# A change to a kernel

A Trainium2 kernel in Tile for eight cores. Each change is traced through the code before it is run; then its result is given, and at the end why.

## The kernel

This version passes the check below.

~~~python
import numpy as np
import concourse.bass as bass
import concourse.tile as tile
from concourse import mybir
from concourse.masks import make_identity
AF = mybir.ActivationFunctionType
OP = mybir.AluOpType
F32 = mybir.dt.float32
BF = mybir.dt.bfloat16
D = 128
FF = 512
NE = 8
NT = 4
NH = 16
HD = 8
SCALE = float(1.0 / np.sqrt(HD))
def input_shard_spec():
    return {"L0_attn_x": (("core_a", "core_b", "hbm"), None, None)}
def kernel(tc, ins, outs):
    nc = tc.nc
    out = outs[0]
    x_in = ins["L0_attn_x"]
    pools = []
    def pool(name, bufs, **kw):
        cm = tc.tile_pool(name=name, bufs=bufs, **kw)
        pools.append(cm)
        return cm.__enter__()
    nc.scalar.preload_act_table_set("natural_log_exp_and_others")
    cst = pool("cst", 1)
    wk = pool("wk", 3)
    ppool = pool("pp", 1)
    psS = pool("psS", 1, space=bass.MemoryType.PSUM)
    psH = pool("psH", 2, space=bass.MemoryType.PSUM)
    psY = pool("psY", 2, space=bass.MemoryType.PSUM)
    x_sb = cst.tile([128, NT, D], BF, name="x_sb")
    nc.sync.dma_start(out=x_sb[:], in_=x_in[0].rearrange("(t p) d -> p t d", p=128))
    W1r = cst.tile([128, NE + 1, FF], BF, name="W1r")
    W2s = cst.tile([128, NE + 1, 4, D], BF, name="W2s")
    wqkvg = cst.tile([128, 400], BF, name="wqkvg")
    w1 = ins["L0_ffn_W1"]
    w2 = ins["L0_ffn_W2"]
    nc.scalar.dma_start(out=wqkvg[:, 384:392], in_=ins["L0_ffn_Wg"][:, :])
    for g in range(4):
        nc.sync.dma_start(out=W1r[:, 2 * g:2 * g + 2, :], in_=w1[2 * g:2 * g + 2].rearrange("e d f -> d e f"))
        nc.scalar.dma_start(out=W2s[:, 2 * g:2 * g + 2, :, :],
                            in_=w2[2 * g:2 * g + 2].rearrange("e (p j) d -> p e j d", j=4))
    nc.sync.dma_start(out=W1r[:, NE, :], in_=ins["L0_ffn_Ws1"][:, :])
    nc.scalar.dma_start(out=W2s[:, NE, :, :], in_=ins["L0_ffn_Ws2"].rearrange("(p j) d -> p j d", j=4))
    nc.sync.dma_start(out=wqkvg[:, 0:128], in_=ins["L0_attn_Wq"][:, :])
    nc.sync.dma_start(out=wqkvg[:, 128:256], in_=ins["L0_attn_Wk"][:, :])
    nc.sync.dma_start(out=wqkvg[:, 256:384], in_=ins["L0_attn_Wv"][:, :])
    Wo = cst.tile([128, D], BF, name="Wo")
    nc.sync.dma_start(out=Wo[:], in_=ins["L0_attn_Wo"][:, :])
    brow = cst.tile([1, NE + 1, 128, 4], BF, name="brow")
    bqkv = cst.tile([1, 384], BF, name="bqkv")
    b2p = cst.tile([128, D], BF, name="b2p")
    bo_bc = cst.tile([128, D], BF, name="bo_bc")
    nc.gpsimd.dma_start(out=brow[:, 0:NE], in_=ins["L0_ffn_b1"].rearrange("(o e) (p j) -> o e p j", o=1, j=4))
    nc.gpsimd.dma_start(out=brow[:, NE], in_=ins["L0_ffn_bs1"].rearrange("(o p j) -> o p j", o=1, j=4))
    nc.gpsimd.memset(b2p[:], 0.0)
    nc.gpsimd.dma_start(out=bqkv[:, 0:128], in_=ins["L0_attn_bq"].rearrange("(o d) -> o d", o=1))
    nc.gpsimd.dma_start(out=bqkv[:, 128:256], in_=ins["L0_attn_bk"].rearrange("(o d) -> o d", o=1))
    nc.gpsimd.dma_start(out=bqkv[:, 256:384], in_=ins["L0_attn_bv"].rearrange("(o d) -> o d", o=1))
    nc.gpsimd.dma_start(out=b2p[0:NE, :], in_=ins["L0_ffn_b2"][:, :])
    nc.gpsimd.dma_start(out=b2p[NE:NE + 1, :], in_=ins["L0_ffn_bs2"].rearrange("(o d) -> o d", o=1))
    nc.gpsimd.dma_start(out=bo_bc[:], in_=ins["L0_attn_bo"].rearrange("(o d) -> o d", o=1).broadcast_to([128, D]))
    ident = cst.tile([128, 128], BF, name="ident")
    make_identity(nc, ident[:])
    cen = cst.tile([128, 128], BF, name="cen")
    nc.vector.tensor_copy(cen[:], ident[:])
    nc.vector.memset(cen[0:1, :], -1.0)
    nc.vector.memset(cen[0:1, 0:1], 0.0)
    eps = cst.tile([128, 1], F32, name="eps")
    nc.vector.memset(eps[:], 1e-5)
    xn = [[cst.tile([128, D], BF, name=f"xn{s}_{i}") for i in range(NT)] for s in range(3)]
    ct = [[cst.tile([128, D], BF, name=f"ct{s}_{i}") for i in range(NT)] for s in range(2)]
    for s in range(3):
        for i in range(NT):
            nc.gpsimd.memset(xn[s][i][:, 0:1], 1.0)
    for s in range(2):
        for i in range(NT):
            nc.gpsimd.memset(ct[s][i][:], 0.0)
            nc.gpsimd.memset(ct[s][i][:, NE:NE + 1], 1.0)
    vaug = [cst.tile([128, NH, HD + 1], BF, name=f"va{i}") for i in range(NT)]
    for i in range(NT):
        nc.gpsimd.memset(vaug[i][:, :, HD:HD + 1], 1.0)
    W1p = cst.tile([128, NE + 1, 4, 128], BF, name="W1p")
    wc = cst.tile([128, 392], BF, name="wc")
    for k, e in enumerate(list(range(NE + 1))):
        ps = psH.tile([128, 512], F32, name="h")
        nc.tensor.matmul(ps[:], lhsT=cen[:], rhs=W1r[:, e, :], start=True, stop=True)
        nc.scalar.copy(out=W1p[:, e, :, :], in_=ps[:].rearrange("q (p j) -> q j p", j=4))
        nc.gpsimd.tensor_copy(W1p[0:1, e, :, :], brow[:, e].rearrange("o p j -> o j p"))
    ps = psH.tile([128, 512], F32, name="h")
    nc.tensor.matmul(ps[:, 0:392], lhsT=cen[:], rhs=wqkvg[:, 0:392], start=True, stop=True)
    nc.scalar.copy(out=wc[:], in_=ps[:, 0:392])
    nc.gpsimd.tensor_copy(wc[0:1, 0:384], bqkv[:])
    wqm = cst.tile([128, 4, 4, 4, HD], BF, name="wqm")
    nc.gpsimd.memset(wqm[:], 0.0)
    for m in range(4):
        nc.gpsimd.tensor_copy(wqm[:, m, :, m, :], wc[:, 0:128].rearrange("p (j m d) -> p j m d", j=4, m=4)[:, :, m, :])
    def layernorm_T(xt, s, i):
        st = wk.tile([128, 6], F32, name="st")
        nc.vector.bn_stats(out=st[:], in_=xt)
        mv = wk.tile([128, 2], F32, name="mv")
        nc.vector.bn_aggr(out=mv[:], in_=st[:])
        rs = wk.tile([128, 1], F32, name="rs")
        nc.scalar.activation(rs[:], mv[:, 1:2], AF.Ln, bias=eps[:], scale=1.0)
        nc.scalar.activation(rs[:], rs[:], AF.Exp, scale=-0.5)
        n = xn[s][i]
        nc.vector.tensor_scalar(out=n[:, 1:D], in0=xt[:, 1:D], scalar1=mv[:, 0:1], scalar2=rs[:],
                                op0=OP.subtract, op1=OP.mult)
        tp = psY.tile([128, 128], BF, name="tp")
        nc.tensor.transpose(tp[:], n[:], ident[:])
        xT = wk.tile([128, 128], BF, name=f"xT{s}", bufs=4)
        nc.vector.tensor_copy(xT[:], tp[:])
        return xT
    def ffn(xT, xt, s, i, acc_out, act_set, bg):
        lg = psY.tile([128, 128], F32, name="tp")
        nc.tensor.matmul(lg[:, 0:NE], lhsT=xT[:], rhs=wc[:, 384:392], start=True, stop=True)
        mx = wk.tile([128, 8], F32, name="mx")
        nc.vector.max(out=mx[:], in_=lg[:, 0:NE])
        nm = wk.tile([128, 1], F32, name="nm")
        nc.vector.tensor_scalar_mul(nm[:], mx[:, 0:1], -1.0)
        ex = wk.tile([128, NE], F32, name="ex")
        nc.scalar.activation(ex[:], lg[:, 0:NE], AF.Exp, bias=nm[:])
        ce = wk.tile([128, NE], F32, name="ce")
        den = wk.tile([128, 1], F32, name="den")
        nc.vector.scalar_tensor_tensor(out=ce[:], in0=lg[:, 0:NE], scalar=mx[:, 1:2], in1=ex[:],
                                       op0=OP.is_ge, op1=OP.mult, accum_out=den[:])
        rd = wk.tile([128, 1], F32, name="rd")
        nc.vector.reciprocal(rd[:], den[:])
        ch = wk.tile([128, NE], F32, name="ch")
        nc.vector.tensor_scalar(out=ch[:], in0=ce[:], scalar1=rd[:], scalar2=0.5, op0=OP.mult, op1=OP.mult)
        cti = ct[s][i]
        nc.vector.tensor_scalar(out=cti[:, 0:NE], in0=ce[:], scalar1=rd[:], scalar2=None, op0=OP.mult)
        tp = psY.tile([128, 128], BF, name="tp")
        nc.tensor.transpose(tp[:], cti[:], ident[:])
        ctT = wk.tile([128, 128], BF, name="ctT")
        nc.vector.tensor_copy(ctT[:], tp[:])
        acc = xt
        for k in range(NE + 1):
            for f in bg.get(k, ()):
                f()
            h = psH.tile([128, 4, 128], F32, name="h")
            for j in range(4):
                nc.tensor.matmul(h[:, j, :], lhsT=W1p[:, k, j, :], rhs=xT[:], start=True, stop=True)
            hs = wk.tile([128, 4, 128], BF, name="hs")
            if k in act_set:
                nc.scalar.activation(hs[:], h[:], AF.Relu)
            else:
                nc.vector.tensor_scalar_max(hs[:], h[:], 0.0)
            y = psY.tile([128, 128], F32, name="tp")
            for j in range(4):
                nc.tensor.matmul(y[:], lhsT=hs[:, j, :], rhs=W2s[:, k, j, :], start=(j == 0),
                                 stop=(j == 3 and k < NE))
            if k == NE:
                nc.tensor.matmul(y[:], lhsT=ctT[:], rhs=b2p[:], start=False, stop=True)
                a2 = acc_out
                sc = 0.5
            else:
                a2t = wk.tile([128, 128], F32, name="acc")
                a2 = a2t[:]
                sc = ch[:, k:k + 1]
            nc.vector.scalar_tensor_tensor(out=a2, in0=y[:], scalar=sc, in1=acc, op0=OP.mult, op1=OP.add)
            acc = a2
    KT = [None] * NT
    QM = [None] * NT
    def qkv(xT, i):
        q = psH.tile([128, 4, 128], F32, name="h")
        for m in range(4):
            nc.tensor.matmul(q[:, m, :], lhsT=wqm[:, m].rearrange("p j m d -> p (j m d)"), rhs=xT[:], start=True, stop=True)
        qs = cst.tile([128, 4, 128], BF, name=f"qs{i}")
        nc.vector.tensor_copy(qs[:], q[:])
        kv = psH.tile([128, 4, 128], F32, name="h")
        nc.tensor.matmul(kv[:, 0, :], lhsT=wc[:, 128:256], rhs=xT[:], start=True, stop=True)
        nc.tensor.matmul(kv[:, 1, :], lhsT=xT[:], rhs=wc[:, 256:384], start=True, stop=True)
        ks = cst.tile([128, 128], BF, name=f"ks{i}")
        nc.vector.tensor_copy(ks[:], kv[:, 0, :])
        nc.vector.tensor_copy(vaug[i][:, :, 0:HD], kv[:, 1, :].rearrange("p (h d) -> p h d", d=HD))
        QM[i] = qs
        KT[i] = ks
    PT = {}
    def unit(ki, qi):
        S = psS.tile([128, 4, 4, 128], F32, name="S")
        for j in range(4):
            nc.tensor.matmul(S[:, j], lhsT=KT[ki][32 * j:32 * j + 32, :], rhs=QM[qi][32 * j:32 * j + 32, :, :],
                             start=True, stop=True)
        P = ppool.tile([128, 4, 4, 128], BF, name=f"P{ki}{qi}")
        for u in range(2):
            nc.scalar.activation(P[:, 2 * u:2 * u + 2], S[:, 2 * u:2 * u + 2], AF.Exp, scale=SCALE)
        PT[ki, qi] = P
    def av(qi):
        cxt = psY.tile([128, NH, HD + 1], F32, name="tp")
        cx = cxt[:]
        for ki in range(NT):
            P = PT[ki, qi]
            for h in range(NH):
                nc.tensor.matmul(cx[:, h, :], lhsT=P[:, h // 4, h % 4, :], rhs=vaug[ki][:, h, :],
                                 start=(ki == 0 and h == 0), stop=(ki == NT - 1), skip_group_check=True)
        return cx
    def attn_out(cx, x1b, qi):
        r = wk.tile([128, NH], F32, name="r")
        nc.vector.reciprocal(r[:], cx[:, :, HD])
        cn = wk.tile([128, NH, HD], BF, name="cn")
        nc.vector.tensor_tensor(out=cn[:], in0=cx[:, :, 0:HD], in1=r[:].unsqueeze(2).broadcast_to([128, NH, HD]), op=OP.mult)
        tp = psY.tile([128, 128], BF, name="tp")
        nc.tensor.transpose(tp[:], cn[:].rearrange("p h d -> p (h d)"), ident[:])
        cT = wk.tile([128, 128], BF, name="cT")
        nc.vector.tensor_copy(cT[:], tp[:])
        o = psY.tile([128, 128], F32, name="tp")
        nc.tensor.matmul(o[:], lhsT=cT[:], rhs=Wo[:], start=True, stop=True)
        x2 = cst.tile([128, 128], F32, name=f"x2_{qi}")
        nc.vector.tensor_tensor(out=x2[:], in0=o[:], in1=x1b, op=OP.add)
        return x2
    x1 = []
    x1b = []
    x2s = {}
    fin = cst.tile([128, NT, D], BF, name="fin")
    def stage1(i, act, bg):
        xT = layernorm_T(x_sb[:, i, :], 0, i)
        x1t = cst.tile([128, 128], F32, name=f"x1_{i}")
        ffn(xT, x_sb[:, i, :], 0, i, x1t[:], act, bg)
        xb = cst.tile([128, 128], F32, name=f"x1b_{i}")
        nc.gpsimd.tensor_tensor(out=xb[:], in0=x1t[:], in1=bo_bc[:], op=OP.add)
        x1.append(x1t)
        x1b.append(xb)
        xT = layernorm_T(x1t[:], 1, i)
        qkv(xT, i)
    def stage3(i, act, bg):
        x2 = x2s[i]
        xT = layernorm_T(x2[:], 2, i)
        ffn(xT, x2[:], 1, i, fin[:, i, :], act, bg)
    def U(k, q):
        return lambda: unit(k, q)
    def A(q):
        def go():
            x2s[q] = attn_out(av(q), x1b[q][:], q)
        return go
    stage1(0, [0, 2, 4, 6, 8], {})
    stage1(1, [0, 2, 4, 6, 8], {2: [U(0, 0)]})
    stage1(2, [1, 4, 7], {1: [U(1, 0)], 3: [U(0, 1)], 6: [U(1, 1)]})
    stage1(3, [3, 6], {1: [U(2, 0)], 2: [U(2, 1)], 4: [U(0, 2)], 6: [U(1, 2)], 8: [U(2, 2)]})
    U(3, 0)()
    A(0)()
    U(3, 1)()
    stage3(0, [3, 6], {1: [U(3, 2)], 2: [A(1)], 4: [U(0, 3)], 6: [U(1, 3)], 7: [A(2)], 8: [U(2, 3)]})
    stage3(1, [1, 4, 7], {1: [U(3, 3)], 4: [A(3)]})
    stage3(2, [0, 2, 4, 6, 8], {})
    stage3(3, [0, 2, 4, 6, 8], {})
    every = cst.tile([128, 8, NT * D], BF, name="every")
    with tc.collective(replica_groups=[list(range(8))], shared_outs=[every[:]], sems=1) as cc:
        (recv,) = cc.sems
        cc.remote_dma_broadcast_einops(every[:], fin[:].rearrange("p t d -> p (t d)"), remote_sem=recv, repeat="R p f -> S p R f")
        cc.wait_inc(recv, 16, acquire=[every[:]])
    nc.sync.dma_start(out=out.rearrange("r (t p) d -> p r t d", p=128), in_=every[:].rearrange("p r (t d) -> p r t d", t=NT))
    for cm in reversed(pools):
        cm.__exit__(None, None, None)
~~~

## The check

Each version is built for the chip and then run in the instruction-level simulator with its race detector on. The run must end, and the outputs must be finite and agree with the reference within bounds. A version can fail by a data race, a semaphore race, a deadlock, NaN or inf, wrong values, a read of memory that it has not written, or a refusal by the build. The simulator fills memory that was never written with NaN and refuses most reads of bytes that still belong to an earlier tile. Tile gives a tile its slot at its first write; tiles of one tag take their slots in the order in which the code first writes them, while other ready work may be reordered; a deadlock over slots is found when the kernel is built. The race detector takes semaphore waits and drains, with what follows from them, as order. Queue order serves between TensorE's matmuls and transposes, except in the row-tile case below; on another engine it does not order a compute instruction's write after an earlier compute instruction's read, whatever the distance. It also counts as data races, when nothing orders them, two engines on one PSUM bank and 32-partition quadrant, reads included; two matmuls from different row tiles of one tiling mode into one bank and quadrant; and two Pool instructions in which different Q7 cores both read or both write the same 16 partitions, the cores being counted from each operand's start partition. A wait on an engine's compute instruction covers its earlier compute instructions. Most reads of SBUF or PSUM bytes last written under another tensor's name are refused, padding included.

## Change 1, to the kernel above

~~~diff
--- before.py
+++ after.py
@@ -8,12 +8,124 @@
 F32 = mybir.dt.float32
 BF = mybir.dt.bfloat16
 D = 128
+D1 = D - 1
 FF = 512
 NE = 8
 NT = 4
 NH = 16
 HD = 8
 SCALE = float(1.0 / np.sqrt(HD))
+class Task:
+    __slots__ = ("name", "engs", "deps", "emit", "banks", "free", "prio", "nd", "succ", "ready", "end", "eng", "where", "idx", "low")
+    def __init__(self, name, engs, deps, emit, banks=None, free=(), low=0.0):
+        self.name, self.engs, self.deps, self.emit = name, engs, deps, emit
+        self.banks, self.free, self.low = banks, free, low
+class Planner:
+    HOP = 200.0
+    def __init__(self):
+        self.tasks = {}
+        self.fixed = {}
+    def arrive(self, name, t):
+        self.fixed[name] = t
+    def add(self, name, engs, deps, emit, **kw):
+        assert name not in self.tasks, name
+        t = Task(name, engs, list(deps), emit, **kw)
+        t.idx = len(self.tasks)
+        self.tasks[name] = t
+    def plan(self, start):
+        T = self.tasks
+        for t in T.values():
+            t.succ, t.nd, t.ready, t.end = [], 0, 0.0, None
+        for t in T.values():
+            for d in t.deps:
+                if d in self.fixed:
+                    t.ready = max(t.ready, self.fixed[d])
+                else:
+                    T[d].succ.append(t)
+                    t.nd += 1
+        order = []
+        indeg = {n: t.nd for n, t in T.items()}
+        q = [t for t in T.values() if t.nd == 0]
+        while q:
+            t = q.pop()
+            order.append(t)
+            for u in t.succ:
+                indeg[u.name] -= 1
+                if indeg[u.name] == 0:
+                    q.append(u)
+        assert len(order) == len(T), [n for n in T if indeg[n]]
+        for t in reversed(order):
+            t.prio = min(t.engs.values()) + max([u.prio + self.HOP for u in t.succ], default=0.0)
+        free_at = dict(start)
+        bank_free = [0.0] * 8
+        holders = {}
+        avail = [t for t in T.values() if t.nd == 0]
+        out = []
+        now = 0.0
+        done = 0
+        while done < len(T):
+            best = None
+            for e in free_at:
+                if free_at[e] > now:
+                    continue
+                cand = None
+                for t in avail:
+                    if e not in t.engs or self.rdy(t, e) > now:
+                        continue
+                    key = (-(t.prio - t.low), t.idx)
+                    if cand is not None and key > cand[0]:
+                        continue
+                    w = self.place(t, bank_free, now) if t.banks else ()
+                    if w is None:
+                        continue
+                    cand = (key, t, w)
+                if cand is not None:
+                    best = (e, cand[1], cand[2])
+                    break
+            if best is None:
+                nxt = [v for v in free_at.values() if v > now]
+                nxt += [r for t in avail for e in t.engs for r in (self.rdy(t, e),) if r > now]
+                nxt += [b for b in bank_free if now < b < 1e17]
+                assert nxt, ("stuck", now, [t.name for t in avail])
+                now = min(nxt)
+                continue
+            e, t, w = best
+            avail.remove(t)
+            t.eng, t.where = e, w
+            t.end = now + t.engs[e]
+            free_at[e] = t.end
+            out.append((now, len(out), t, e, w))
+            for b in w:
+                bank_free[b] = 1e18
+            if w:
+                holders[t.name] = w
+            for f in t.free:
+                nm, part = f if isinstance(f, tuple) else (f, None)
+                for b in (holders[nm] if part is None else holders[nm][2 * part:2 * part + 2]):
+                    bank_free[b] = t.end + self.HOP
+            done += 1
+            for u in t.succ:
+                u.nd -= 1
+                if u.nd == 0:
+                    avail.append(u)
+        self.makespan = max(t.end for t in T.values())
+        return out
+    def rdy(self, t, e):
+        r = t.ready
+        for d in t.deps:
+            if d in self.fixed:
+                continue
+            p = self.tasks[d]
+            r = max(r, p.end + (self.HOP if p.eng != e else (0.0 if e == "PE" else 5.0)))
+        return r
+    @staticmethod
+    def place(t, bank_free, now):
+        if t.banks == "S":
+            return (0, 1, 2, 3) if all(bank_free[b] <= now for b in range(4)) else None
+        for b in ((4, 5, 6, 7, 0, 1, 2, 3) if t.banks == "any" else (4, 5, 6, 7)):
+            if bank_free[b] <= now:
+                return (b,)
+        return None
 def input_shard_spec():
     return {"L0_attn_x": (("core_a", "core_b", "hbm"), None, None)}
 def kernel(tc, ins, outs):
@@ -29,230 +141,354 @@
     cst = pool("cst", 1)
     wk = pool("wk", 3)
     ppool = pool("pp", 1)
-    psS = pool("psS", 1, space=bass.MemoryType.PSUM)
-    psH = pool("psH", 2, space=bass.MemoryType.PSUM)
-    psY = pool("psY", 2, space=bass.MemoryType.PSUM)
+    psum = pool("psum", 1, space=bass.MemoryType.PSUM)
     x_sb = cst.tile([128, NT, D], BF, name="x_sb")
-    nc.sync.dma_start(out=x_sb[:], in_=x_in[0].rearrange("(t p) d -> p t d", p=128))
     W1r = cst.tile([128, NE + 1, FF], BF, name="W1r")
+    W1p = cst.tile([128, NE + 1, FF], BF, name="W1p")
     W2s = cst.tile([128, NE + 1, 4, D], BF, name="W2s")
-    wqkvg = cst.tile([128, 400], BF, name="wqkvg")
+    wr = cst.tile([128, 400], BF, name="wr")
+    wc = cst.tile([128, 392], BF, name="wc")
+    Wo = cst.tile([128, D], BF, name="Wo")
+    b2p = cst.tile([128, D], BF, name="b2p")
+    bo_bc = cst.tile([128, D], BF, name="bo_bc")
     w1 = ins["L0_ffn_W1"]
     w2 = ins["L0_ffn_W2"]
-    nc.scalar.dma_start(out=wqkvg[:, 384:392], in_=ins["L0_ffn_Wg"][:, :])
-    for g in range(4):
-        nc.sync.dma_start(out=W1r[:, 2 * g:2 * g + 2, :], in_=w1[2 * g:2 * g + 2].rearrange("e d f -> d e f"))
-        nc.scalar.dma_start(out=W2s[:, 2 * g:2 * g + 2, :, :],
-                            in_=w2[2 * g:2 * g + 2].rearrange("e (p j) d -> p e j d", j=4))
-    nc.sync.dma_start(out=W1r[:, NE, :], in_=ins["L0_ffn_Ws1"][:, :])
+    def ld2(eng, lo, hi):
+        eng.dma_start(out=W2s[:, lo:hi, :, :], in_=w2[lo:hi].rearrange("e (p j) d -> p e j d", j=4))
+    nc.sync.dma_start(out=x_sb[:], in_=x_in[0].rearrange("(p t) d -> p t d", t=NT))
+    nc.scalar.dma_start(out=W1r[:, NE, :], in_=ins["L0_ffn_Ws1"][:, :])
+    nc.sync.dma_start(out=wr[:, 384:392], in_=ins["L0_ffn_Wg"][:, :])
+    nc.scalar.dma_start(out=W1r[:, 0:2, :], in_=w1[0:2].rearrange("e d f -> d e f"))
+    nc.sync.dma_start(out=W1p[D1:D, 0:NE, :], in_=ins["L0_ffn_b1"].rearrange("(o e) f -> o e f", o=1))
+    nc.sync.dma_start(out=W1p[D1:D, NE, :], in_=ins["L0_ffn_bs1"].rearrange("(o f) -> o f", o=1))
     nc.scalar.dma_start(out=W2s[:, NE, :, :], in_=ins["L0_ffn_Ws2"].rearrange("(p j) d -> p j d", j=4))
-    nc.sync.dma_start(out=wqkvg[:, 0:128], in_=ins["L0_attn_Wq"][:, :])
-    nc.sync.dma_start(out=wqkvg[:, 128:256], in_=ins["L0_attn_Wk"][:, :])
-    nc.sync.dma_start(out=wqkvg[:, 256:384], in_=ins["L0_attn_Wv"][:, :])
-    Wo = cst.tile([128, D], BF, name="Wo")
-    nc.sync.dma_start(out=Wo[:], in_=ins["L0_attn_Wo"][:, :])
-    brow = cst.tile([1, NE + 1, 128, 4], BF, name="brow")
-    bqkv = cst.tile([1, 384], BF, name="bqkv")
-    b2p = cst.tile([128, D], BF, name="b2p")
-    bo_bc = cst.tile([128, D], BF, name="bo_bc")
-    nc.gpsimd.dma_start(out=brow[:, 0:NE], in_=ins["L0_ffn_b1"].rearrange("(o e) (p j) -> o e p j", o=1, j=4))
-    nc.gpsimd.dma_start(out=brow[:, NE], in_=ins["L0_ffn_bs1"].rearrange("(o p j) -> o p j", o=1, j=4))
-    nc.gpsimd.memset(b2p[:], 0.0)
-    nc.gpsimd.dma_start(out=bqkv[:, 0:128], in_=ins["L0_attn_bq"].rearrange("(o d) -> o d", o=1))
-    nc.gpsimd.dma_start(out=bqkv[:, 128:256], in_=ins["L0_attn_bk"].rearrange("(o d) -> o d", o=1))
-    nc.gpsimd.dma_start(out=bqkv[:, 256:384], in_=ins["L0_attn_bv"].rearrange("(o d) -> o d", o=1))
-    nc.gpsimd.dma_start(out=b2p[0:NE, :], in_=ins["L0_ffn_b2"][:, :])
-    nc.gpsimd.dma_start(out=b2p[NE:NE + 1, :], in_=ins["L0_ffn_bs2"].rearrange("(o d) -> o d", o=1))
-    nc.gpsimd.dma_start(out=bo_bc[:], in_=ins["L0_attn_bo"].rearrange("(o d) -> o d", o=1).broadcast_to([128, D]))
+    nc.sync.dma_start(out=W1r[:, 2:4, :], in_=w1[2:4].rearrange("e d f -> d e f"))
+    ld2(nc.sync, 0, 2)
+    nc.sync.dma_start(out=W1r[:, 4:6, :], in_=w1[4:6].rearrange("e d f -> d e f"))
+    ld2(nc.sync, 2, 4)
+    nc.sync.dma_start(out=W1r[:, 6:8, :], in_=w1[6:8].rearrange("e d f -> d e f"))
+    ld2(nc.sync, 4, 6)
+    ld2(nc.sync, 6, 8)
     ident = cst.tile([128, 128], BF, name="ident")
     make_identity(nc, ident[:])
     cen = cst.tile([128, 128], BF, name="cen")
-    nc.vector.tensor_copy(cen[:], ident[:])
-    nc.vector.memset(cen[0:1, :], -1.0)
-    nc.vector.memset(cen[0:1, 0:1], 0.0)
+    nc.gpsimd.memset(cen[:], 0.0)
+    nc.gpsimd.affine_select(out=cen[:], in_=cen[:], compare_op=OP.not_equal, fill=-1.0, base=-(D - 1), pattern=[[0, 128]],
+                            channel_multiplier=1)
+    nc.gpsimd.tensor_tensor(out=cen[:], in0=cen[:], in1=ident[:], op=OP.add)
     eps = cst.tile([128, 1], F32, name="eps")
-    nc.vector.memset(eps[:], 1e-5)
     xn = [[cst.tile([128, D], BF, name=f"xn{s}_{i}") for i in range(NT)] for s in range(3)]
     ct = [[cst.tile([128, D], BF, name=f"ct{s}_{i}") for i in range(NT)] for s in range(2)]
+    vaug = [cst.tile([128, NH, HD + 1], BF, name=f"va{i}") for i in range(NT)]
+    wqm = cst.tile([128, 4, 4, 4, HD], BF, name="wqm")
+    nc.vector.memset(eps[:], 1e-5)
+    nc.vector.memset(wc[:, 384:392], 0.0)
     for s in range(3):
         for i in range(NT):
-            nc.gpsimd.memset(xn[s][i][:, 0:1], 1.0)
+            nc.vector.memset(xn[s][i][:, D1:D], 1.0)
+    nc.vector.memset(b2p[:], 0.0)
     for s in range(2):
         for i in range(NT):
-            nc.gpsimd.memset(ct[s][i][:], 0.0)
-            nc.gpsimd.memset(ct[s][i][:, NE:NE + 1], 1.0)
-    vaug = [cst.tile([128, NH, HD + 1], BF, name=f"va{i}") for i in range(NT)]
+            nc.vector.memset(ct[s][i][:], 0.0)
+            nc.vector.memset(ct[s][i][:, NE:NE + 1], 1.0)
+    nc.vector.memset(wqm[:], 0.0)
     for i in range(NT):
-        nc.gpsimd.memset(vaug[i][:, :, HD:HD + 1], 1.0)
-    W1p = cst.tile([128, NE + 1, 4, 128], BF, name="W1p")
-    wc = cst.tile([128, 392], BF, name="wc")
-    for k, e in enumerate(list(range(NE + 1))):
-        ps = psH.tile([128, 512], F32, name="h")
-        nc.tensor.matmul(ps[:], lhsT=cen[:], rhs=W1r[:, e, :], start=True, stop=True)
-        nc.scalar.copy(out=W1p[:, e, :, :], in_=ps[:].rearrange("q (p j) -> q j p", j=4))
-        nc.gpsimd.tensor_copy(W1p[0:1, e, :, :], brow[:, e].rearrange("o p j -> o j p"))
-    ps = psH.tile([128, 512], F32, name="h")
-    nc.tensor.matmul(ps[:, 0:392], lhsT=cen[:], rhs=wqkvg[:, 0:392], start=True, stop=True)
-    nc.scalar.copy(out=wc[:], in_=ps[:, 0:392])
-    nc.gpsimd.tensor_copy(wc[0:1, 0:384], bqkv[:])
-    wqm = cst.tile([128, 4, 4, 4, HD], BF, name="wqm")
-    nc.gpsimd.memset(wqm[:], 0.0)
-    for m in range(4):
-        nc.gpsimd.tensor_copy(wqm[:, m, :, m, :], wc[:, 0:128].rearrange("p (j m d) -> p j m d", j=4, m=4)[:, :, m, :])
-    def layernorm_T(xt, s, i):
-        st = wk.tile([128, 6], F32, name="st")
-        nc.vector.bn_stats(out=st[:], in_=xt)
-        mv = wk.tile([128, 2], F32, name="mv")
-        nc.vector.bn_aggr(out=mv[:], in_=st[:])
-        rs = wk.tile([128, 1], F32, name="rs")
-        nc.scalar.activation(rs[:], mv[:, 1:2], AF.Ln, bias=eps[:], scale=1.0)
-        nc.scalar.activation(rs[:], rs[:], AF.Exp, scale=-0.5)
-        n = xn[s][i]
-        nc.vector.tensor_scalar(out=n[:, 1:D], in0=xt[:, 1:D], scalar1=mv[:, 0:1], scalar2=rs[:],
-                                op0=OP.subtract, op1=OP.mult)
-        tp = psY.tile([128, 128], BF, name="tp")
-        nc.tensor.transpose(tp[:], n[:], ident[:])
-        xT = wk.tile([128, 128], BF, name=f"xT{s}", bufs=4)
-        nc.vector.tensor_copy(xT[:], tp[:])
-        return xT
-    def ffn(xT, xt, s, i, acc_out, act_set, bg):
-        lg = psY.tile([128, 128], F32, name="tp")
-        nc.tensor.matmul(lg[:, 0:NE], lhsT=xT[:], rhs=wc[:, 384:392], start=True, stop=True)
-        mx = wk.tile([128, 8], F32, name="mx")
-        nc.vector.max(out=mx[:], in_=lg[:, 0:NE])
-        nm = wk.tile([128, 1], F32, name="nm")
-        nc.vector.tensor_scalar_mul(nm[:], mx[:, 0:1], -1.0)
-        ex = wk.tile([128, NE], F32, name="ex")
-        nc.scalar.activation(ex[:], lg[:, 0:NE], AF.Exp, bias=nm[:])
-        ce = wk.tile([128, NE], F32, name="ce")
-        den = wk.tile([128, 1], F32, name="den")
-        nc.vector.scalar_tensor_tensor(out=ce[:], in0=lg[:, 0:NE], scalar=mx[:, 1:2], in1=ex[:],
-                                       op0=OP.is_ge, op1=OP.mult, accum_out=den[:])
-        rd = wk.tile([128, 1], F32, name="rd")
-        nc.vector.reciprocal(rd[:], den[:])
-        ch = wk.tile([128, NE], F32, name="ch")
-        nc.vector.tensor_scalar(out=ch[:], in0=ce[:], scalar1=rd[:], scalar2=0.5, op0=OP.mult, op1=OP.mult)
-        cti = ct[s][i]
-        nc.vector.tensor_scalar(out=cti[:, 0:NE], in0=ce[:], scalar1=rd[:], scalar2=None, op0=OP.mult)
-        tp = psY.tile([128, 128], BF, name="tp")
-        nc.tensor.transpose(tp[:], cti[:], ident[:])
-        ctT = wk.tile([128, 128], BF, name="ctT")
-        nc.vector.tensor_copy(ctT[:], tp[:])
-        acc = xt
-        for k in range(NE + 1):
-            for f in bg.get(k, ()):
-                f()
-            h = psH.tile([128, 4, 128], F32, name="h")
+        nc.vector.memset(vaug[i][:, :, HD:HD + 1], 1.0)
+    nc.gpsimd.dma_start(out=b2p[0:NE, :], in_=ins["L0_ffn_b2"][:, :])
+    nc.gpsimd.dma_start(out=b2p[NE:NE + 1, :], in_=ins["L0_ffn_bs2"].rearrange("(o d) -> o d", o=1))
+    for n, nm in enumerate(("q", "k", "v")):
+        nc.gpsimd.dma_start(out=wc[D1:D, 128 * n:128 * n + 128], in_=ins["L0_attn_b" + nm].rearrange("(o d) -> o d", o=1))
+    for n, nm in enumerate(("q", "k", "v")):
+        nc.sync.dma_start(out=wr[:, 128 * n:128 * n + 128], in_=ins["L0_attn_W" + nm][:, :])
+    nc.sync.dma_start(out=Wo[:], in_=ins["L0_attn_Wo"][:, :])
+    nc.sync.dma_start(out=bo_bc[:], in_=ins["L0_attn_bo"].rearrange("(o d) -> o d", o=1).broadcast_to([128, D]))
+    pl = Planner()
+    pl.arrive("x", 2470)
+    pl.arrive("Wg", 3000)
+    pl.arrive("W1r8", 3070)
+    for e in range(NE):
+        pl.arrive(f"W1r{e}", (4000, 5200, 6700, 8100)[e // 2])
+        pl.arrive(f"W2_{e}", (6000, 7400, 8800, 9500)[e // 2])
+    pl.arrive("W2_8", 4500)
+    pl.arrive("qkv", 10500)
+    pl.arrive("b2", 6000)
+    V = {}
+    cnt = [0]
+    vec, act_, pool_ = nc.vector, nc.scalar, nc.gpsimd
+    def ps(where, shape, dt=F32):
+        cnt[0] += 1
+        return psum.tile(shape, dt, name=f"ps{cnt[0]}", offset=2048 * where[0])
+    def mk(name, shape, dt=F32, **kw):
+        V[name] = cst.tile(shape, dt, name=name.replace("/", "_"), **kw)
+        return V[name]
+    def ev(e, o, i_):
+        if e == "ACT":
+            act_.copy(out=o, in_=i_)
+        else:
+            vec.tensor_copy(o, i_)
+    def mm(o, l, r, start=True, stop=True, **kw):
+        nc.tensor.matmul(o, lhsT=l, rhs=r, start=start, stop=stop, **kw)
+    def t_wp(e):
+        def p(eng, w):
+            V[f"wps{e}"] = ps(w, [128, FF])
+            mm(V[f"wps{e}"][:], cen[:], W1r[:, e, :])
+        def v(eng, w):
+            ev(eng, W1p[0:D1, e, :], V[f"wps{e}"][0:D1, :])
+        pl.add(f"wp{e}", {"PE": 430}, [f"W1r{e}"], p, banks="any")
+        pl.add(f"wpe{e}", {"ACT": 478, "DVE": 598}, [f"wp{e}"], v, free=(f"wp{e}",))
+    def t_wpg():
+        def p(eng, w):
+            V["wg"] = ps(w, [128, 512])
+            mm(V["wg"][:, 0:NE], cen[:], wr[:, 384:392])
+        pl.add("wpg", {"PE": 50}, ["Wg"], p, banks="any")
+        pl.add("wpge", {"DVE": 75}, ["wpg"], lambda eng, w: ev(eng, wc[0:D1, 384:392], V["wg"][0:D1, 0:NE]), free=("wpg",))
+    def t_wpq():
+        def p(eng, w):
+            V["wq"] = ps(w, [128, 512])
+            mm(V["wq"][:, 0:384], cen[:], wr[:, 0:384])
+        def c(eng, w):
+            for m in range(4):
+                pool_.tensor_copy(wqm[:, m, :, m, :],
+                                  wc[:, 0:128].rearrange("p (j m d) -> p j m d", j=4, m=4)[:, :, m, :])
+        pl.add("wpq", {"PE": 200}, ["qkv"], p, banks="any")
+        pl.add("wpqe", {"ACT": 370, "DVE": 470}, ["wpq"], lambda eng, w: ev(eng, wc[0:D1, 0:384], V["wq"][0:D1, 0:384]),
+               free=("wpq",))
+        pl.add("wqm", {"POOL": 600}, ["wpqe"], c)
+    def t_ln(s, i, xname, xget, bank):
+        n = f"{s}_{i}"
+        def b(eng, w):
+            st = mk("st/" + n, [128, 6])
+            mv = mk("mv/" + n, [128, 2])
+            vec.bn_stats(out=st[:], in_=xget())
+            vec.bn_aggr(out=mv[:], in_=st[:])
+        def r(eng, w):
+            rs = mk("rs/" + n, [128, 1])
+            act_.activation(rs[:], V["mv/" + n][:, 1:2], AF.Ln, bias=eps[:], scale=1.0)
+            act_.activation(rs[:], rs[:], AF.Exp, scale=-0.5)
+        def x(eng, w):
+            vec.tensor_scalar(out=xn[s][i][:, 0:D1], in0=xget()[:, 0:D1], scalar1=V["mv/" + n][:, 0:1],
+                              scalar2=V["rs/" + n][:], op0=OP.subtract, op1=OP.mult)
+        def p(eng, w):
+            V["lt/" + n] = ps(w, [128, 1024], BF)
+            nc.tensor.transpose(V["lt/" + n][:, 0:128], xn[s][i][:], ident[:])
+        def c(eng, w):
+            V["xT" + n] = cst.tile([128, 128], BF, name=f"xT{n}")
+            ev(eng, V["xT" + n][:], V["lt/" + n][:, 0:128])
+        pl.add("bn" + n, {"DVE": 280}, [xname], b)
+        pl.add("rs" + n, {"ACT": 430}, ["bn" + n], r)
+        pl.add("xn" + n, {"DVE": 223}, ["rs" + n], x)
+        pl.add("lt" + n, {"PE": 66}, ["xn" + n], p, banks=bank)
+        pl.add("xT" + n, {"DVE": 131, "ACT": 158}, ["lt" + n], c, free=("lt" + n,))
+    def t_gate(s, i, bank):
+        n = f"{s}_{i}"
+        def p(eng, w):
+            V["lg/" + n] = ps(w, [128, 512])
+            mm(V["lg/" + n][:, 0:NE], V["xT" + n][:], wc[:, 384:392])
+        def g1(eng, w):
+            mx = mk("mx/" + n, [128, 8])
+            nm = mk("nm/" + n, [128, 1])
+            vec.max(out=mx[:], in_=V["lg/" + n][:, 0:NE])
+            vec.tensor_scalar_mul(nm[:], mx[:, 0:1], -1.0)
+        def g2(eng, w):
+            ex = mk("ex/" + n, [128, NE])
+            act_.activation(ex[:], V["lg/" + n][:, 0:NE], AF.Exp, bias=V["nm/" + n][:])
+        def g3(eng, w):
+            ce = mk("ce/" + n, [128, NE])
+            dn = mk("dn/" + n, [128, 1])
+            rd = mk("rd/" + n, [128, 1])
+            vec.scalar_tensor_tensor(out=ce[:], in0=V["lg/" + n][:, 0:NE], scalar=V["mx/" + n][:, 1:2], in1=V["ex/" + n][:],
+                                     op0=OP.is_ge, op1=OP.mult, accum_out=dn[:])
+            vec.reciprocal(rd[:], dn[:])
+            mk("xs/" + n, [128, NE, D], BF)
+        def sc(q):
+            def f(eng, w):
+                en = vec if eng == "DVE" else pool_
+                for e in (2 * q, 2 * q + 1):
+                    en.tensor_scalar(out=V["xs/" + n][:, e, :], in0=xn[s][i][:], scalar1=V["ce/" + n][:, e:e + 1],
+                                     scalar2=V["rd/" + n][:], op0=OP.mult, op1=OP.mult)
+            return f
+        def tr(h):
+            def f(eng, w):
+                V[f"xst{h}/" + n] = ps(w, [128, 8, 128], BF)
+                for a in range(4):
+                    nc.tensor.transpose(V[f"xst{h}/" + n][:, a, :], V["xs/" + n][:, 4 * h + a, :], ident[:])
+            return f
+        def te(h):
+            def f(eng, w):
+                t = mk(f"xTe{h}/" + n, [128, 4, D], BF)
+                ev(eng, t[:], V[f"xst{h}/" + n][:, 0:4, :])
+            return f
+        def cc(eng, w):
+            pool_.tensor_scalar(out=ct[s // 2][i][:, 0:NE], in0=V["ce/" + n][:], scalar1=V["rd/" + n][:], scalar2=1.0,
+                                op0=OP.mult, op1=OP.mult)
+        def cp(eng, w):
+            V["ctt/" + n] = ps(w, [128, 1024], BF)
+            nc.tensor.transpose(V["ctt/" + n][:, 0:128], ct[s // 2][i][:], ident[:])
+        def ce_(eng, w):
+            t = mk("ctT/" + n, [128, 128], BF)
+            ev(eng, t[:], V["ctt/" + n][:, 0:128])
+        pl.add("lg" + n, {"PE": 50}, ["xT" + n, "wpge"], p, banks=bank)
+        pl.add("ga" + n, {"DVE": 145}, ["lg" + n], g1)
+        pl.add("gb" + n, {"ACT": 151}, ["ga" + n], g2)
+        pl.add("gc" + n, {"DVE": 215}, ["gb" + n], g3, free=("lg" + n,))
+        for q in range(4):
+            pl.add(f"xs{q}_{n}", {"DVE": 330, "POOL": 680}, ["gc" + n], sc(q))
+        for h in range(2):
+            pl.add(f"xt{h}_{n}", {"PE": 264}, [f"xs{2 * h}_{n}", f"xs{2 * h + 1}_{n}"], tr(h), banks=bank)
+            pl.add(f"xe{h}_{n}", {"DVE": 332, "ACT": 478}, [f"xt{h}_{n}"], te(h), free=(f"xt{h}_{n}",))
+        pl.add("ct" + n, {"POOL": 130}, ["gc" + n], cc)
+        pl.add("cp" + n, {"PE": 66}, ["ct" + n], cp, banks=bank)
+        pl.add("ce" + n, {"DVE": 131, "ACT": 158}, ["cp" + n], ce_, free=("cp" + n,))
+    fin = cst.tile([128, NT, D], BF, name="fin")
+    def w1v(k, j):
+        return W1p[:, k, :].rearrange("q (p j) -> q j p", j=4)[:, j, :]
+    def t_ffn(s, i, bank, gate_on):
+        n = f"{s}_{i}"
+        ks = [NE] + list(range(NE))
+        prev = None
+        for o, k in enumerate(ks):
+            def hp(eng, w, k=k):
+                h = ps(w, [128, 4, 128])
+                V[f"h{k}/" + n] = h
+                rhs = V["xT" + n][:] if k == NE else V[f"xTe{k // 4}/" + n][:, k % 4, :]
+                for j in range(4):
+                    mm(h[:, j, :], w1v(k, j), rhs)
+            def re(eng, w, k=k):
+                hs = wk.tile([128, 4, 128], BF, name="hs", bufs=16)
+                V[f"hs{k}/" + n] = hs
+                if eng == "ACT":
+                    act_.activation(hs[:], V[f"h{k}/" + n][:], AF.Relu)
+                else:
+                    vec.tensor_scalar_max(hs[:], V[f"h{k}/" + n][:], 0.0)
+            def yp(eng, w, k=k, o=o):
+                if o == 0:
+                    V["y/" + n] = ps(w, [128, 512])
+                y = V["y/" + n][:, 0:128]
+                hs = V[f"hs{k}/" + n]
+                for j in range(4):
+                    mm(y, hs[:, j, :], W2s[:, k, j, :], start=(o == 0 and j == 0), stop=False)
+                if o == NE:
+                    mm(y, V["ctT/" + n][:], b2p[:], start=False, stop=True)
+            src = "xT" + n if k == NE else f"xe{k // 4}_{n}"
+            gd = [gate_on] if (o == 0 and gate_on) else []
+            pl.add(f"h{k}_{n}", {"PE": 268}, [src, f"wpe{k}"] + gd, hp, banks=bank)
+            pl.add(f"r{k}_{n}", {"ACT": 478, "DVE": 598}, [f"h{k}_{n}"], re, free=(f"h{k}_{n}",))
+            d = [f"r{k}_{n}", f"W2_{k}"] + ([prev] if prev else []) + (["ce" + n, "b2"] if o == NE else [])
+            pl.add(f"y{k}_{n}", {"PE": 268 if o < NE else 335}, d, yp, **({"banks": bank} if o == 0 else {}))
+            prev = f"y{k}_{n}"
+        def fi(eng, w):
+            y = V["y/" + n][:, 0:128]
+            if s == 0:
+                t = cst.tile([128, 128], F32, name=f"x1_{i}")
+                V[f"x1_{i}"] = t
+                vec.scalar_tensor_tensor(out=t[:], in0=y, scalar=0.5, in1=x_sb[:, i, :], op0=OP.mult, op1=OP.add)
+            else:
+                vec.scalar_tensor_tensor(out=fin[:, i, :], in0=y, scalar=0.5, in1=V[f"x2_{i}"][:], op0=OP.mult, op1=OP.add)
+        pl.add("fin" + n, {"DVE": 200}, [prev], fi, free=(f"y{NE}_{n}",))
+    def t_qkv(i, bank):
+        n = f"1_{i}"
+        def xb(eng, w):
+            t = cst.tile([128, 128], F32, name=f"x1b_{i}")
+            V[f"x1b_{i}"] = t
+            pool_.tensor_tensor(out=t[:], in0=V[f"x1_{i}"][:], in1=bo_bc[:], op=OP.add)
+        def qp(eng, w):
+            V[f"qp{i}"] = ps(w, [128, 4, 128])
+            for m in range(4):
+                mm(V[f"qp{i}"][:, m, :], wqm[:, m].rearrange("p j m d -> p (j m d)"), V["xT" + n][:])
+        def qe(eng, w):
+            V[f"qs{i}"] = cst.tile([128, 4, 128], BF, name=f"qs{i}")
+            ev(eng, V[f"qs{i}"][:], V[f"qp{i}"][:])
+        def kp(eng, w):
+            V[f"kp{i}"] = ps(w, [128, 4, 128])
+            mm(V[f"kp{i}"][:, 0, :], wc[:, 128:256], V["xT" + n][:])
+            mm(V[f"kp{i}"][:, 1, :], V["xT" + n][:], wc[:, 256:384])
+        def ke(eng, w):
+            V[f"ks{i}"] = cst.tile([128, 128], BF, name=f"ks{i}")
+            ev(eng, V[f"ks{i}"][:], V[f"kp{i}"][:, 0, :])
+        def ve(eng, w):
+            ev(eng, vaug[i][:, :, 0:HD], V[f"kp{i}"][:, 1, :].rearrange("p (h d) -> p h d", d=HD))
+        pl.add(f"x1b{i}", {"POOL": 250}, [f"fin0_{i}"], xb)
+        pl.add(f"qp{i}", {"PE": 268}, ["xT" + n, "wqm"], qp, banks=bank)
+        pl.add(f"qe{i}", {"ACT": 478, "DVE": 598}, [f"qp{i}"], qe, free=(f"qp{i}",))
+        pl.add(f"kp{i}", {"PE": 134}, ["xT" + n, "wqm"], kp, banks=bank)
+        pl.add(f"ke{i}", {"ACT": 158, "DVE": 200}, [f"kp{i}"], ke)
+        pl.add(f"ve{i}", {"ACT": 158, "DVE": 200}, [f"kp{i}", f"ke{i}"], ve, free=(f"kp{i}",))
+    def t_unit(ki, qi):
+        n = f"{ki}{qi}"
+        def sp(eng, w):
+            S = [ps((2 * u,), [128, 2, 4, 128]) for u in range(2)]
+            V["S" + n] = S
             for j in range(4):
-                nc.tensor.matmul(h[:, j, :], lhsT=W1p[:, k, j, :], rhs=xT[:], start=True, stop=True)
-            hs = wk.tile([128, 4, 128], BF, name="hs")
-            if k in act_set:
-                nc.scalar.activation(hs[:], h[:], AF.Relu)
-            else:
-                nc.vector.tensor_scalar_max(hs[:], h[:], 0.0)
-            y = psY.tile([128, 128], F32, name="tp")
-            for j in range(4):
-                nc.tensor.matmul(y[:], lhsT=hs[:, j, :], rhs=W2s[:, k, j, :], start=(j == 0),
-                                 stop=(j == 3 and k < NE))
-            if k == NE:
-                nc.tensor.matmul(y[:], lhsT=ctT[:], rhs=b2p[:], start=False, stop=True)
-                a2 = acc_out
-                sc = 0.5
-            else:
-                a2t = wk.tile([128, 128], F32, name="acc")
-                a2 = a2t[:]
-                sc = ch[:, k:k + 1]
-            nc.vector.scalar_tensor_tensor(out=a2, in0=y[:], scalar=sc, in1=acc, op0=OP.mult, op1=OP.add)
-            acc = a2
-    KT = [None] * NT
-    QM = [None] * NT
-    def qkv(xT, i):
-        q = psH.tile([128, 4, 128], F32, name="h")
-        for m in range(4):
-            nc.tensor.matmul(q[:, m, :], lhsT=wqm[:, m].rearrange("p j m d -> p (j m d)"), rhs=xT[:], start=True, stop=True)
-        qs = cst.tile([128, 4, 128], BF, name=f"qs{i}")
-        nc.vector.tensor_copy(qs[:], q[:])
-        kv = psH.tile([128, 4, 128], F32, name="h")
-        nc.tensor.matmul(kv[:, 0, :], lhsT=wc[:, 128:256], rhs=xT[:], start=True, stop=True)
-        nc.tensor.matmul(kv[:, 1, :], lhsT=xT[:], rhs=wc[:, 256:384], start=True, stop=True)
-        ks = cst.tile([128, 128], BF, name=f"ks{i}")
-        nc.vector.tensor_copy(ks[:], kv[:, 0, :])
-        nc.vector.tensor_copy(vaug[i][:, :, 0:HD], kv[:, 1, :].rearrange("p (h d) -> p h d", d=HD))
-        QM[i] = qs
-        KT[i] = ks
-    PT = {}
-    def unit(ki, qi):
-        S = psS.tile([128, 4, 4, 128], F32, name="S")
-        for j in range(4):
-            nc.tensor.matmul(S[:, j], lhsT=KT[ki][32 * j:32 * j + 32, :], rhs=QM[qi][32 * j:32 * j + 32, :, :],
-                             start=True, stop=True)
-        P = ppool.tile([128, 4, 4, 128], BF, name=f"P{ki}{qi}")
+                mm(S[j // 2][:, j % 2], V[f"ks{ki}"][32 * j:32 * j + 32, :], V[f"qs{qi}"][32 * j:32 * j + 32, :, :])
+            V["P" + n] = ppool.tile([128, 4, 4, 128], BF, name="P" + n)
+        pl.add("S" + n, {"PE": 500}, sorted({f"ke{ki}", f"qe{qi}"}), sp, banks="S")
         for u in range(2):
-            nc.scalar.activation(P[:, 2 * u:2 * u + 2], S[:, 2 * u:2 * u + 2], AF.Exp, scale=SCALE)
-        PT[ki, qi] = P
-    def av(qi):
-        cxt = psY.tile([128, NH, HD + 1], F32, name="tp")
-        cx = cxt[:]
-        for ki in range(NT):
-            P = PT[ki, qi]
-            for h in range(NH):
-                nc.tensor.matmul(cx[:, h, :], lhsT=P[:, h // 4, h % 4, :], rhs=vaug[ki][:, h, :],
-                                 start=(ki == 0 and h == 0), stop=(ki == NT - 1), skip_group_check=True)
-        return cx
-    def attn_out(cx, x1b, qi):
-        r = wk.tile([128, NH], F32, name="r")
-        nc.vector.reciprocal(r[:], cx[:, :, HD])
-        cn = wk.tile([128, NH, HD], BF, name="cn")
-        nc.vector.tensor_tensor(out=cn[:], in0=cx[:, :, 0:HD], in1=r[:].unsqueeze(2).broadcast_to([128, NH, HD]), op=OP.mult)
-        tp = psY.tile([128, 128], BF, name="tp")
-        nc.tensor.transpose(tp[:], cn[:].rearrange("p h d -> p (h d)"), ident[:])
-        cT = wk.tile([128, 128], BF, name="cT")
-        nc.vector.tensor_copy(cT[:], tp[:])
-        o = psY.tile([128, 128], F32, name="tp")
-        nc.tensor.matmul(o[:], lhsT=cT[:], rhs=Wo[:], start=True, stop=True)
-        x2 = cst.tile([128, 128], F32, name=f"x2_{qi}")
-        nc.vector.tensor_tensor(out=x2[:], in0=o[:], in1=x1b, op=OP.add)
-        return x2
-    x1 = []
-    x1b = []
-    x2s = {}
-    fin = cst.tile([128, NT, D], BF, name="fin")
-    def stage1(i, act, bg):
-        xT = layernorm_T(x_sb[:, i, :], 0, i)
-        x1t = cst.tile([128, 128], F32, name=f"x1_{i}")
-        ffn(xT, x_sb[:, i, :], 0, i, x1t[:], act, bg)
-        xb = cst.tile([128, 128], F32, name=f"x1b_{i}")
-        nc.gpsimd.tensor_tensor(out=xb[:], in0=x1t[:], in1=bo_bc[:], op=OP.add)
-        x1.append(x1t)
-        x1b.append(xb)
-        xT = layernorm_T(x1t[:], 1, i)
-        qkv(xT, i)
-    def stage3(i, act, bg):
-        x2 = x2s[i]
-        xT = layernorm_T(x2[:], 2, i)
-        ffn(xT, x2[:], 1, i, fin[:, i, :], act, bg)
-    def U(k, q):
-        return lambda: unit(k, q)
-    def A(q):
-        def go():
-            x2s[q] = attn_out(av(q), x1b[q][:], q)
-        return go
-    stage1(0, [0, 2, 4, 6, 8], {})
-    stage1(1, [0, 2, 4, 6, 8], {2: [U(0, 0)]})
-    stage1(2, [1, 4, 7], {1: [U(1, 0)], 3: [U(0, 1)], 6: [U(1, 1)]})
-    stage1(3, [3, 6], {1: [U(2, 0)], 2: [U(2, 1)], 4: [U(0, 2)], 6: [U(1, 2)], 8: [U(2, 2)]})
-    U(3, 0)()
-    A(0)()
-    U(3, 1)()
-    stage3(0, [3, 6], {1: [U(3, 2)], 2: [A(1)], 4: [U(0, 3)], 6: [U(1, 3)], 7: [A(2)], 8: [U(2, 3)]})
-    stage3(1, [1, 4, 7], {1: [U(3, 3)], 4: [A(3)]})
-    stage3(2, [0, 2, 4, 6, 8], {})
-    stage3(3, [0, 2, 4, 6, 8], {})
+            def ex(eng, w, u=u):
+                act_.activation(V["P" + n][:, 2 * u:2 * u + 2], V["S" + n][u][:], AF.Exp, scale=SCALE)
+            pl.add(f"E{u}_{n}", {"ACT": 904}, ["S" + n], ex, free=(("S" + n, u),))
+    def t_av(qi, bank):
+        def ap(eng, w):
+            cx = ps(w, [128, 512])[:, 0:NH * (HD + 1)].rearrange("p (h d) -> p h d", d=HD + 1)
+            V[f"cx{qi}"] = cx
+            for ki in range(NT):
+                P = V[f"P{ki}{qi}"]
+                for h in range(NH):
+                    mm(cx[:, h, :], P[:, h // 4, h % 4, :], vaug[ki][:, h, :], start=(ki == 0 and h == 0),
+                       stop=(ki == NT - 1), skip_group_check=True)
+        def nr(eng, w):
+            cx = V[f"cx{qi}"]
+            r = mk(f"r/{qi}", [128, NH])
+            vec.reciprocal(r[:], cx[:, :, HD])
+            cn = mk(f"cn/{qi}", [128, NH, HD], BF)
+            vec.tensor_tensor(out=cn[:], in0=cx[:, :, 0:HD], in1=r[:].unsqueeze(2).broadcast_to([128, NH, HD]), op=OP.mult)
+        def tp(eng, w):
+            V[f"wt{qi}"] = ps(w, [128, 1024], BF)
+            nc.tensor.transpose(V[f"wt{qi}"][:, 0:128], V[f"cn/{qi}"][:].rearrange("p h d -> p (h d)"), ident[:])
+        def te(eng, w):
+            ev(eng, mk(f"cT/{qi}", [128, 128], BF)[:], V[f"wt{qi}"][:, 0:128])
+        def op(eng, w):
+            V[f"wo{qi}"] = ps(w, [128, 512])
+            mm(V[f"wo{qi}"][:, 0:128], V[f"cT/{qi}"][:], Wo[:])
+        def oe(eng, w):
+            V[f"x2_{qi}"] = cst.tile([128, 128], F32, name=f"x2_{qi}")
+            vec.tensor_tensor(out=V[f"x2_{qi}"][:], in0=V[f"wo{qi}"][:, 0:128], in1=V[f"x1b_{qi}"][:], op=OP.add)
+        pl.add(f"av{qi}", {"PE": 1760}, [f"E{u}_{k}{qi}" for k in range(NT) for u in range(2)] + [f"ve{k}" for k in range(NT)],
+               ap, banks=bank)
+        pl.add(f"nr{qi}", {"DVE": 300}, [f"av{qi}"], nr, free=(f"av{qi}",))
+        pl.add(f"wt{qi}", {"PE": 66}, [f"nr{qi}"], tp, banks=bank)
+        pl.add(f"we{qi}", {"DVE": 131, "ACT": 158}, [f"wt{qi}"], te, free=(f"wt{qi}",))
+        pl.add(f"wo{qi}", {"PE": 66}, [f"we{qi}"], op, banks=bank)
+        pl.add(f"x2{qi}", {"DVE": 200}, [f"wo{qi}", f"x1b{qi}"], oe, free=(f"wo{qi}",))
+    t_wpg()
+    for e in [NE] + list(range(NE)):
+        t_wp(e)
+    t_wpq()
+    for i in range(NT):
+        bk = "any" if i < 2 else "low"
+        t_ln(0, i, "x", lambda i=i: x_sb[:, i, :], bk)
+        t_gate(0, i, bk)
+        t_ffn(0, i, bk, None if i < 2 else f"y{NE - 1}_0_{i - 2}")
+        t_ln(1, i, f"fin0_{i}", lambda i=i: V[f"x1_{i}"][:], "low")
+        t_qkv(i, "low")
+    for a in range(NT):
+        for ki, qi in [(a, b) for b in range(a)] + [(b, a) for b in range(a)] + [(a, a)]:
+            t_unit(ki, qi)
+    for i in range(NT):
+        bk = "any" if i >= 2 else "low"
+        t_av(i, "low")
+        t_ln(2, i, f"x2{i}", lambda i=i: V[f"x2_{i}"][:], "low")
+        t_gate(2, i, bk)
+        t_ffn(2, i, bk, None if i < 2 else f"y{NE - 1}_2_{i - 2}")
+    plan = pl.plan({"PE": 2600.0, "ACT": 1500.0, "DVE": 500.0, "POOL": 5500.0})
+    with tc.manual_schedule(engines={mybir.EngineType.PE, mybir.EngineType.Activation, mybir.EngineType.DVE,
+                                     mybir.EngineType.Pool}):
+        for _, _, t, e, w in plan:
+            t.emit(e, w)
     every = cst.tile([128, 8, NT * D], BF, name="every")
     with tc.collective(replica_groups=[list(range(8))], shared_outs=[every[:]], sems=1) as cc:
         (recv,) = cc.sems
         cc.remote_dma_broadcast_einops(every[:], fin[:].rearrange("p t d -> p (t d)"), remote_sem=recv, repeat="R p f -> S p R f")
         cc.wait_inc(recv, 16, acquire=[every[:]])
-    nc.sync.dma_start(out=out.rearrange("r (t p) d -> p r t d", p=128), in_=every[:].rearrange("p r (t d) -> p r t d", t=NT))
+    nc.sync.dma_start(out=out.rearrange("r (p t) d -> p r t d", t=NT), in_=every[:].rearrange("p r (t d) -> p r t d", t=NT))
     for cm in reversed(pools):
         cm.__exit__(None, None, None)
~~~

### Trace

1. The diff, hunk by hunk.
   - `Task` and `Planner`: build-time Python, a list scheduler over four engines and eight PSUM banks.
   - Pools: `psS`, `psH`, `psY` become one `psum` pool. Its tiles carry `offset=2048 * where[0]`.
   - Loads: x and the output go to `(p t)`. The folded row moves from 0 to 127. Biases are loaded straight into `W1p[D1:D]` and `wc[D1:D]`. `b1`, `bs1` and `bo` move to `nc.sync`.
   - `cen` is built on Pool. Memsets move to VectorE.
   - The gate weight is applied to xn (`xs`, `xTe`) and all experts accumulate in one bank `y`. `hs` has 16 slots.
   - Attention keeps its shapes, with S split into two two-bank tiles.
   - Emission runs inside `tc.manual_schedule`.

2. `cen`. The `affine_select` value is -127 + p. It is nonzero for p<127, which keeps 0, and zero at p=127, which takes fill -1. Adding `ident` gives cen[127,127] = 0. The product is W[q] - W[127] for q<127. A centred row sums to zero, so xn[127] = -(the others), and dropping column 127 is exact algebra. `xn[:, D1:D]` is 1.0 and row 127 of `W1p` holds the bias. Closed.

3. Is row 127 written before each read? `W1p[D1:D, 0:NE, :]` and `W1p[D1:D, NE, :]` arrive by DMA, and `W1p[0:D1, e, :]` by `ev`. `wc[D1:D, 0:384]` comes from three Pool DMAs. `wc[:, 384:392]` is zeroed first, then its rows 0 to 126 are written, so the gate bias is 0. `wqm` is zeroed and its copies take all 128 rows of `wc`. A compute write at partitions 0:127 starts at 0; only DMA touches partition 127 alone. Closed.

4. Can `nc.sync` load these biases? The Trainium skill says a casting DMA must come from GpSimd. The weights and x already reach BF tiles from sync and scalar, so they are bf16. The dtype of `b1`, `bs1` and `bo` is not printed; an fp32 bias would be refused. One input set with bf16 weights and x makes bf16 biases likely, but this stays a small residue.

5. FFN algebra. `xs` = xn·ce·rd with ce·rd ≥ 0, and its column 127 becomes the gate weight, so h = g·(W1x+b) and relu(h) = g·relu(W1x+b). Expert 8 uses plain `xT`. `y` starts only at `o == 0 and j == 0`, runs 9×4 matmuls and then ctT·b2p, with `ct` column 8 = 1 for the shared bias. `fin` multiplies by 0.5. This equals the old sum. `w1v` gives hidden unit 4p+j on partition p, matching W2s `(p j)`. Closed.

6. x order. Row p·4+t sits at [p, t], and the output uses the same view. Attention sums over all 512 keys without a mask, so permuting rows is harmless. Closed.

7. Task names and dependencies. `h3_0_1` needs `xe0_0_1` and `wpe3`, both added. `y8` is emitted first (o=0, holds the bank), and `fin` frees `y8_n`. `h8_0_2` waits on `y7_0_0`. `lg` needs `wpge`. `S12` needs `ke1` and `qe2`; `av` needs eight E and four ve. Tile names such as `xT0_0`, `xTe0_0_0`, `ctT_0_0` and `x2_0` do not collide. Each `V` entry is set by a predecessor's emit. Closed.

8. PSUM banks. A place is taken by setting `bank_free` to 1e18, and freed at the reader's end plus 200. The freeing task is therefore appended to `out` before the next holder, and list order respects release before reuse. S tiles sit at offsets 0 and 4096, banks 0-1 and 2-3. `S[j // 2][:, j % 2]` puts row tile j in bank j, so different row tiles never share a bank, across units too. E0 frees banks 0,1 and E1 frees 2,3, as `holders[nm][2*part:...]` says. A transposed bf16 tile has 1024 elements, 2 KiB, one bank. Only the written columns are read.

9. Can the planner stall on banks? Persistent holders are the `y` tiles: two open, and the third only after `y7` of the first, whose `fin` needs no bank. Every other holder is freed by tasks that take none. `S` needs banks 0-3, which "any" tasks hold for finite time. No `stuck` assertion follows.

10. Two engines on one bank: `ke` and `ve` both read `kp`, but `ve` depends on `ke`, and Tile serialises a bank within a tensor. `lg` is read by ga, gb, gc in a chain. `y` is read only by `fin` after `y7`. Closed.

11. `hs`, bufs=16: can a 17th relu be emitted before any holder's `y`? The planner does not count these slots, and only `h8` is gated, so `h0` to `h7` of tiles 2 and 3 may run early. A 17th live tile would put the relu ahead of its releaser, a deadlock. Priorities: y costs 268+200 per link, and h leads its own y by about 268+200+478+200 = 1146, so h runs two or three experts ahead. `y7_0_0` feeds `h8_0_2`, so tiles 0 and 1 outrank tiles 2 and 3.

12. The weight stall around 6000 to 8800: tiles 0 and 1 can hold about three experts each, near 6. ACT and DVE together offer about 15.6 µs by 8800, against nine `wpe` (about 4.5), roughly 6 of relus for tiles 0 and 1, and gates near 3 per tile, partly on Pool. Little is left for tiles 2 and 3, so 16 looks sufficient. In stage 2, W2 is resident and y follows promptly. This is an estimate, not a proof.

13. SBUF in rough bytes: W1r, W1p, W2s 27648; P 65536; hs, xs, xTe 49152; `every` 8192; the rest about 30 KB plus some ninety small tiles. About 190 KB against 208 KiB. It fits.

14. Operands: Pool ops `tensor_scalar`, `tensor_tensor` and `tensor_copy` touch SBUF only. `scalar_tensor_tensor` has one PSUM input. Every VectorE input starts at partition 0. ACT uses Ln, Exp, Relu and copy. Strided lhsT stays at 128 columns. `xs` slices are disjoint between DVE and Pool. Consecutive Pool ops share start partitions. Closed.

15. Values: g is folded before the bf16 rounding of xs, a rounding of the same size as before; accumulation in fp32 PSUM replaces fp32 SBUF adds. No large drift.

16. How `offset` and `manual_schedule` act inside the builder is not shown. Nothing printed contradicts their use.

17. Weighing: no certain fault was found. The riskiest access is the relu's `wk.tile(..., name="hs", bufs=16)`, closed by the priority lead from `y7_0_0` to `h8_0_2` together with engine load. A slot deadlock is the leading residual, then a refusal over a bias dtype. The forecast is a pass.

Verdict before the run: it passes the check (chance of passing: 75 in 100).

### Result

The version passed the check.

## Why change 1 passed

A near version deadlocked:

~~~text
concourse.bass_interp.DeadlockException: Deadlock detected!
Tile mv_240 (needed by I-242, InstBNStatsAggregate from kernel.py::263) is waiting for a slot of tag 'mv' (without tag= or offset=, a tile's tag is its name) of pool 'wk' (bufs=3); all of that tag's slots are held by mv_217, mv_221, mv_230.
If the tiles on a line above must be live at the same time, raise bufs= for their tag or give some of them another tag.
Core 0, ins I-243, InstTensorScalarPtr from kernel.py::269 deadlocked waiting for instruction I-242, InstBNStatsAggregate from kernel.py::263 to start in instruction I-243
[cut]
~~~

From that version to this one:

~~~diff
--- before.py
+++ after.py
@@ -220,5 +220,5 @@
         return psum.tile(shape, dt, name=f"ps{cnt[0]}", offset=2048 * where[0])
     def mk(name, shape, dt=F32, **kw):
-        V[name] = wk.tile(shape, dt, name=name.split("/")[0], **kw)
+        V[name] = cst.tile(shape, dt, name=name.replace("/", "_"), **kw)
         return V[name]
     def ev(e, o, i_):
~~~

The change emits work in the planner's order, and `tc.manual_schedule` names DVE among its engines. The planner counts PSUM banks but no SBUF slots, so a tag with few slots can be overrun.

By its constants, x arrives at 2470 and each bn task takes 280 on DVE. `rs0_0` can start at 2950 and ends at 3380 at the earliest, so the first xn is ready at 3580. Four bn tasks back to back would place the fourth at 3310, ahead of that xn. Each `mv` is still needed by its xn.

The near version drew `mv` from `wk`, tag `mv`, three slots. Its message fits exactly. I-242, the `bn_aggr` writing `mv_240`, waits for a slot held by `mv_217`, `mv_221`, `mv_230`. The `tensor_scalar` I-243 waits on I-242. Each held `mv` is last read by its xn, which the planner can place only on DVE. An xn ahead of I-242 would have run and freed its slot, so the reads that would free one stand behind the waiter on DVE.

The passing `mk` allocates `cst.tile(shape, dt, name=name.replace("/", "_"), **kw)`: one tag for each tile, so no `mk` tile waits for another. The rule is in the code and the message: tiles of one tag share `bufs` slots. The earlier kernel kept three `mv` slots safe because each layernorm's reads follow its own writes in code, with no planner order imposed.

On a chip. No chip run of this version is shown, and a pass in the simulator leaves that open.

The trace in hindsight. The forecast was right. Step 7, "Tile names such as ... do not collide", came nearest to the cause, but it never asked whether the `mk` tiles could share slots; the slot question was asked only of `hs`, in steps 11 and 12.

Step 11 claims too much where it says "A 17th live tile would put the relu ahead of its releaser, a deadlock": `hs` is released by y on PE, a different engine, so a stall alone closes no cycle; one closes only if that y, or PE work ahead of it, waits for the stalled relu or for work behind it. In the near run, reader and waiter were both on DVE.

For the simulator, the pass settles the bias dtype doubt of step 4 and shows that the tiles of step 13 fit. Of step 12 it shows only that 16 `hs` slots do not deadlock, not that a 17th tile never waits. Step 4 rested on a guess, step 16 on how `offset` and `manual_schedule` act inside the builder, which is not shown.

To carry over. When a hand-made planner fixes engine order, list every tag with fewer slots than live tiles. Check whether a waiting first write precedes, on the same engine, the read that would free its slot.
